# Two-step lag between weight transposes and gather matmuls on the tensor engine, and per-quarter tap reductions on the vector engine

A Trainium2 kernel in raw Bass, reviewed for correctness before it was run.

## The reference

~~~python
import numpy as np
import jax
import jax.numpy as jnp
def _softmax(x, axis=-1):
    return jax.nn.softmax(x, axis=axis)
def _gelu(x):
    return jax.nn.gelu(x, approximate=True)
def _silu(x):
    return jax.nn.silu(x)
def _sigmoid(x):
    return jax.nn.sigmoid(x)
def _layernorm(x, axis=-1, eps=1e-05):
    m = jnp.mean(x, axis=axis, keepdims=True)
    v = jnp.var(x, axis=axis, keepdims=True)
    return (x - m) / jnp.sqrt(v + eps)
def _scatter_add(tgt, idx, src, axis=0):
    return tgt.at[idx].add(src)
def _segment_sum(src, seg, n):
    return jax.ops.segment_sum(src, seg, n)
kernel_name = 'mk_metaformer_d1_conv_nhwc256_r4_212c16'
def setup_inputs(seed: int=0):
    np.random.seed(seed)
    _w = jnp.asarray
    def _rec_inputs():
        import jax
        import jax.numpy as jnp
        _gk = jax.random.key(seed)
        x = 7.22e-05 + 1 * jax.random.normal(jax.random.fold_in(_gk, 1), (8, 16, 16, 64), jnp.float32)
        return x
    x = _rec_inputs()
    def _L0_conv_setup():
        import jax, jax.numpy as jnp
        import numpy as np
        B, H, W, C = (8, 16, 16, 64)
        G, K = (8, 3)
        GC = C // G
        K2 = K * K
        KD = 3
        OFFSET_SCALE = 1.0
        PAD = (K - 1) // 2
        EPS = 1e-06
        def _bilinear_gather(xg, px, py, Hp, Wp):
            x0 = jnp.floor(px)
            y0 = jnp.floor(py)
            wx1 = px - x0
            wy1 = py - y0
            x0i = x0.astype(jnp.int32)
            y0i = y0.astype(jnp.int32)
            def corner(xi, yi, wgt):
                valid = (xi >= 0) & (xi < Wp) & (yi >= 0) & (yi < Hp)
                idx = jnp.clip(yi, 0, Hp - 1) * Wp + jnp.clip(xi, 0, Wp - 1)
                v = jnp.take_along_axis(xg, idx[..., None], axis=2)
                return v * (wgt * valid)[..., None]
            return corner(x0i, y0i, (1 - wx1) * (1 - wy1)) + corner(x0i + 1, y0i, wx1 * (1 - wy1)) + corner(x0i, y0i + 1, (1 - wx1) * wy1) + corner(x0i + 1, y0i + 1, wx1 * wy1)
        key = jax.random.key(seed)
        ks = jax.random.split(key, 8)
        def r(k, shp, s):
            return jax.random.normal(k, shp, jnp.float32) * s
        return {'inputs': jax.random.normal(ks[0], (B, H, W, C), jnp.float32), 'w_in': r(ks[1], (C, C), 0.02), 'b_in': jnp.zeros((C,), jnp.float32), 'dw_kernel': r(ks[2], (KD, KD, 1, C), 0.1), 'dw_bias': jnp.zeros((C,), jnp.float32), 'ln_gamma': jnp.ones((C,), jnp.float32), 'ln_beta': jnp.zeros((C,), jnp.float32), 'w_off': r(ks[3], (C, 2 * G * K2), 0.01), 'b_off': jnp.zeros((2 * G * K2,), jnp.float32), 'w_mask': r(ks[4], (C, G * K2), 0.01), 'b_mask': jnp.zeros((G * K2,), jnp.float32), 'w_out': r(ks[5], (C, C), 0.02), 'b_out': jnp.zeros((C,), jnp.float32)}
    _L0_conv_all = _L0_conv_setup()
    _L0_conv_in = {k: v for k, v in _L0_conv_all.items() if k in ('w_in', 'b_in', 'dw_kernel', 'dw_bias', 'ln_gamma', 'ln_beta', 'w_off', 'b_off', 'w_mask', 'b_mask', 'w_out', 'b_out')}
    del _L0_conv_all
    def _L0_ffn_setup():
        import jax, jax.numpy as jnp
        import numpy as np
        TOP_K = 2
        LN_EPS = 1e-05
        key = jax.random.key(seed)
        ks = jax.random.split(key, 8)
        B, S, D, E, H = (16, 256, 64, 8, 256)
        x = jax.random.normal(ks[0], (B, S, D), dtype=jnp.float32)
        Wr = jax.random.normal(ks[1], (D, E), dtype=jnp.float32) * 0.1
        br = jnp.zeros((E,), dtype=jnp.float32)
        ln_g = jnp.ones((E, D), dtype=jnp.float32)
        ln_b = jnp.zeros((E, D), dtype=jnp.float32)
        W1 = jax.random.normal(ks[2], (E, D, H), dtype=jnp.float32) * (1.0 / np.sqrt(D))
        b1 = jnp.zeros((E, H), dtype=jnp.float32)
        W2 = jax.random.normal(ks[3], (E, H, D), dtype=jnp.float32) * (1.0 / np.sqrt(H))
        b2 = jnp.zeros((E, D), dtype=jnp.float32)
        return {'x': x, 'Wr': Wr, 'br': br, 'ln_g': ln_g, 'ln_b': ln_b, 'W1': W1, 'b1': b1, 'W2': W2, 'b2': b2}
    _L0_ffn_all = _L0_ffn_setup()
    _L0_ffn_in = {k: v for k, v in _L0_ffn_all.items() if k in ('Wr', 'br', 'ln_g', 'ln_b', 'W1', 'b1', 'W2', 'b2')}
    del _L0_ffn_all
    return {'x': x, 'L0_conv_w_in': _L0_conv_in['w_in'], 'L0_conv_b_in': _L0_conv_in['b_in'], 'L0_conv_dw_kernel': _L0_conv_in['dw_kernel'], 'L0_conv_dw_bias': _L0_conv_in['dw_bias'], 'L0_conv_ln_gamma': _L0_conv_in['ln_gamma'], 'L0_conv_ln_beta': _L0_conv_in['ln_beta'], 'L0_conv_w_off': _L0_conv_in['w_off'], 'L0_conv_b_off': _L0_conv_in['b_off'], 'L0_conv_w_mask': _L0_conv_in['w_mask'], 'L0_conv_b_mask': _L0_conv_in['b_mask'], 'L0_conv_w_out': _L0_conv_in['w_out'], 'L0_conv_b_out': _L0_conv_in['b_out'], 'L0_ffn_Wr': _L0_ffn_in['Wr'], 'L0_ffn_br': _L0_ffn_in['br'], 'L0_ffn_ln_g': _L0_ffn_in['ln_g'], 'L0_ffn_ln_b': _L0_ffn_in['ln_b'], 'L0_ffn_W1': _L0_ffn_in['W1'], 'L0_ffn_b1': _L0_ffn_in['b1'], 'L0_ffn_W2': _L0_ffn_in['W2'], 'L0_ffn_b2': _L0_ffn_in['b2']}
def reference(x, L0_conv_w_in, L0_conv_b_in, L0_conv_dw_kernel, L0_conv_dw_bias, L0_conv_ln_gamma, L0_conv_ln_beta, L0_conv_w_off, L0_conv_b_off, L0_conv_w_mask, L0_conv_b_mask, L0_conv_w_out, L0_conv_b_out, L0_ffn_Wr, L0_ffn_br, L0_ffn_ln_g, L0_ffn_ln_b, L0_ffn_W1, L0_ffn_b1, L0_ffn_W2, L0_ffn_b2):
    import jax
    import jax.numpy as jnp
    def _L0_conv_ref(inputs, w_in, b_in, dw_kernel, dw_bias, ln_gamma, ln_beta, w_off, b_off, w_mask, b_mask, w_out, b_out):
        import jax, jax.numpy as jnp
        import numpy as np
        B, H, W, C = (8, 16, 16, 64)
        G, K = (8, 3)
        GC = C // G
        K2 = K * K
        KD = 3
        OFFSET_SCALE = 1.0
        PAD = (K - 1) // 2
        EPS = 1e-06
        def _bilinear_gather(xg, px, py, Hp, Wp):
            x0 = jnp.floor(px)
            y0 = jnp.floor(py)
            wx1 = px - x0
            wy1 = py - y0
            x0i = x0.astype(jnp.int32)
            y0i = y0.astype(jnp.int32)
            def corner(xi, yi, wgt):
                valid = (xi >= 0) & (xi < Wp) & (yi >= 0) & (yi < Hp)
                idx = jnp.clip(yi, 0, Hp - 1) * Wp + jnp.clip(xi, 0, Wp - 1)
                v = jnp.take_along_axis(xg, idx[..., None], axis=2)
                return v * (wgt * valid)[..., None]
            return corner(x0i, y0i, (1 - wx1) * (1 - wy1)) + corner(x0i + 1, y0i, wx1 * (1 - wy1)) + corner(x0i, y0i + 1, (1 - wx1) * wy1) + corner(x0i + 1, y0i + 1, wx1 * wy1)
        x_proj = inputs @ w_in + b_in
        x1 = jax.lax.conv_general_dilated(inputs, dw_kernel, (1, 1), 'SAME', dimension_numbers=('NHWC', 'HWIO', 'NHWC'), feature_group_count=C) + dw_bias
        mu = jnp.mean(x1, -1, keepdims=True)
        var = jnp.mean(jnp.square(x1 - mu), -1, keepdims=True)
        x1 = (x1 - mu) * jax.lax.rsqrt(var + EPS) * ln_gamma + ln_beta
        x1 = jax.nn.gelu(x1, approximate=False)
        offset = (x1 @ w_off + b_off).reshape(B, H, W, G, K2, 2)
        mask = jax.nn.softmax((x1 @ w_mask + b_mask).reshape(B, H, W, G, K2), axis=-1)
        ky, kx = jnp.meshgrid(jnp.arange(K) - PAD, jnp.arange(K) - PAD, indexing='ij')
        kx = kx.reshape(-1).astype(jnp.float32)
        ky = ky.reshape(-1).astype(jnp.float32)
        px = (PAD + jnp.arange(W, dtype=jnp.float32))[None, None, :, None, None] + (kx + offset[..., 0]) * OFFSET_SCALE
        py = (PAD + jnp.arange(H, dtype=jnp.float32))[None, :, None, None, None] + (ky + offset[..., 1]) * OFFSET_SCALE
        Hp, Wp = (H + 2 * PAD, W + 2 * PAD)
        x_pad = jnp.pad(x_proj, ((0, 0), (PAD, PAD), (PAD, PAD), (0, 0)))
        xg = x_pad.reshape(B, Hp * Wp, G, GC).transpose(0, 2, 1, 3)
        N = H * W * K2
        pxf = px.transpose(0, 3, 1, 2, 4).reshape(B, G, N)
        pyf = py.transpose(0, 3, 1, 2, 4).reshape(B, G, N)
        samp = _bilinear_gather(xg, pxf, pyf, Hp, Wp).reshape(B, G, H, W, K2, GC)
        maskg = mask.transpose(0, 3, 1, 2, 4)
        out = jnp.sum(samp * maskg[..., None], axis=4)
        out = out.transpose(0, 2, 3, 1, 4).reshape(B, H, W, C)
        return out @ w_out + b_out
    def _L0_ffn_ref(x, Wr, br, ln_g, ln_b, W1, b1, W2, b2):
        import jax, jax.numpy as jnp
        import numpy as np
        TOP_K = 2
        LN_EPS = 1e-05
        B, S, D = x.shape
        N = B * S
        xt = x.reshape(N, D)
        logits = xt @ Wr + br
        probs = jax.nn.softmax(logits, axis=-1)
        top_p, top_idx = jax.lax.top_k(probs, TOP_K)
        weights = top_p / top_p.sum(axis=-1, keepdims=True)
        mu = xt.mean(axis=-1, keepdims=True)
        var = ((xt - mu) ** 2).mean(axis=-1, keepdims=True)
        xn = (xt - mu) * jax.lax.rsqrt(var + LN_EPS)
        xe = xn[None, :, :] * ln_g[:, None, :] + ln_b[:, None, :]
        h = jax.nn.gelu(jnp.einsum('end,edh->enh', xe, W1) + b1[:, None, :], approximate=False)
        y = jnp.einsum('enh,ehd->end', h, W2) + b2[:, None, :]
        y_tok = jnp.transpose(y, (1, 0, 2))
        sel = jnp.take_along_axis(y_tok, top_idx[:, :, None], axis=1)
        out = (weights[:, :, None] * sel).sum(axis=1)
        return out.reshape(B, S, D)
    def _gn(v, G=32, eps=1e-05):
        B_, H_, W_, C_ = v.shape
        g = v.reshape(B_, H_, W_, G, C_ // G)
        m = jnp.mean(g, axis=(1, 2, 4), keepdims=True)
        s = jnp.var(g, axis=(1, 2, 4), keepdims=True)
        return ((g - m) / jnp.sqrt(s + eps)).reshape(v.shape)
    def _ln_c(v, eps=1e-06):
        m = jnp.mean(v, axis=-1, keepdims=True)
        s = jnp.var(v, axis=-1, keepdims=True)
        return (v - m) / jnp.sqrt(s + eps)
    def _ln_t(v, eps=1e-05):
        m = jnp.mean(v, axis=-1, keepdims=True)
        s = jnp.var(v, axis=-1, keepdims=True)
        return (v - m) / jnp.sqrt(s + eps)
    def _to_tokens(v):
        B_, H_, W_, C_ = v.shape
        return v.reshape(B_, H_ * W_, C_)
    def _from_tokens(t, like):
        return t.reshape(like.shape)
    x = x + _L0_conv_ref(_ln_c(x), L0_conv_w_in, L0_conv_b_in, L0_conv_dw_kernel, L0_conv_dw_bias, L0_conv_ln_gamma, L0_conv_ln_beta, L0_conv_w_off, L0_conv_b_off, L0_conv_w_mask, L0_conv_b_mask, L0_conv_w_out, L0_conv_b_out)
    t = _to_tokens(x)
    t = t + _L0_ffn_ref(_ln_t(t), L0_ffn_Wr, L0_ffn_br, L0_ffn_ln_g, L0_ffn_ln_b, L0_ffn_W1, L0_ffn_b1, L0_ffn_W2, L0_ffn_b2)
    x = _from_tokens(t, x)
    return x
_drawn_inputs = setup_inputs
def setup_inputs(seed=0):
    import zlib
    import numpy as np
    out = dict(_drawn_inputs(seed))
    spreads = {'L0_conv_b_in': (0.0, 0.27),
     'L0_conv_dw_bias': (0.0, 2.0),
     'L0_conv_ln_gamma': (1.0, 0.6),
     'L0_conv_ln_beta': (0.0, 2.0),
     'L0_conv_b_off': (0.0, 2.0),
     'L0_conv_b_out': (0.0, 0.1),
     'L0_ffn_br': (0.0, 0.1),
     'L0_ffn_ln_g': (1.0, 0.2),
     'L0_ffn_ln_b': (0.0, 0.1),
     'L0_ffn_b1': (0.0, 0.1),
     'L0_ffn_b2': (0.0, 0.1)}
    factors = {'L0_conv_dw_kernel': 23.092, 'L0_conv_w_off': 22.519}
    for name, (base, spread) in spreads.items():
        noise = np.random.default_rng([zlib.crc32(name.encode()), seed]).standard_normal(out[name].shape)
        drawn = base * np.exp(spread * noise) if base else spread * noise
        out[name] = jnp.asarray(drawn.astype(out[name].dtype))
    for name, factor in factors.items():
        out[name] = (out[name] * factor).astype(out[name].dtype)
    return out
~~~

## The kernel before

This version passed the check below.

Parts that the change does not touch are left out, as marked.

~~~python
from contextlib import ExitStack
import concourse.bass as bass
from concourse import mybir
F32 = mybir.dt.float32
F16 = mybir.dt.float16
ALU = mybir.AluOpType
ACT = mybir.ActivationFunctionType
AX = mybir.AxisListType
P = 128
B, H, W, C = 8, 16, 16, 64
G, K2 = 8, 9
GC = C // G
Q = G // 2
S = G * K2
TILES = B * H * W // P
PAIRS = B // 2
TP = TILES // PAIRS
HW = H * W
CELLS, LOC = 4, 5
KC = H * CELLS
NV = GC * 2 * LOC
NP = Q * K2
TR = 4
NG = NP // TR
PB = 6
NBK = NP // PB
WC = 3
SC = S // WC
E, HID = 8, 256
HC = HID // P
HR = 4
DR = 3
W_SCALE = 2.0 ** 8
V_SCALE = 2.0 ** 6
LINKS = 41
PE_IN = [18, 19, 20, 21, 22, 23, 24, 25] + [26, 27, 28, 29, 30, 31, 32, 33]
ACT_UNIT = [20, 20, 21, 22, 23, 24, 25, 26] + [27, 28, 29, 30, 31, 32, 33, 34]
PE_OUT = [21, 21, 22, 23, 24, 25, 26, 27] + [30, 30, 31, 31, 32, 33, 34, 35]
def first(i):
    return isinstance(i, int) and i == 0
def last(i):
    return isinstance(i, int) and i == PAIRS - 1
CI = {}
_at = 0
for _name, _n in (("ident", P), ("ubase", S), ("vbase", 2 * S), ("pix", H), ("loc", LOC), ("thr", CELLS - 1),
                  ("before", E * E), ("mhalf", 4)):
    CI[_name] = (_at, _at + _n)
    _at += _n
NCONST = _at
def build(nc, x, affine, taps, dw_bias, vectors, W1, b1, W2, b2, table, out):
    x_d = x.rearrange("b h w c -> (b h w) c").rearrange("(t p) c -> p t c", p=P)
    out_d = out.rearrange("b h w c -> (b h w) c").rearrange("(t p) c -> p t c", p=P)
    with ExitStack() as ctx:
        def sb(name, shape, dtype=F32):
            return ctx.enter_context(nc.sbuf_tensor(name, shape, dtype))
        def bank(name):
            return ctx.enter_context(nc.psum_tensor(name, [P, 512], F32))
        def sem(name):
            return ctx.enter_context(nc.semaphore(name))
        const = sb("const", [P, NCONST])
        x_tok = sb("x_tok", [P, TILES, C])
        aff = sb("aff", [C + 1, 2 * C + 3 * S + E])
        w_in_s = aff[:, 0:C]
        w_out_s = aff[:, C:2 * C]
        w_om = aff[:, 2 * C:2 * C + 3 * S]
        w_r = aff[:, 2 * C + 3 * S:]
        dw_diag = sb("dw_diag", [C + 1, K2, C])
        vec = sb("vec", [C, 2 + E + E * (C + 1)])
        gam = vec[:, 0:1]
        bet = vec[:, 1:2]
        lng_t = vec[:, 2:2 + E]
        lnb_col = vec[:, 2 + E:].rearrange("c (e m) -> c e m", e=E)
        w1_s = sb("w1_s", [C + 1, E * HID])
        w2_s = sb("w2_s", [P, E * HC, C])
        b2_bc = sb("b2_bc", [P, E * C])
        ident = const[:, CI["ident"][0]:CI["ident"][1]]
        before = const[:, CI["before"][0]:CI["before"][1]]
        mhalf = const[:, CI["mhalf"][0]:CI["mhalf"][1]]
        pix = const[:, CI["pix"][0]:CI["pix"][1]].unsqueeze(1)
        loc = const[:, CI["loc"][0]:CI["loc"][1]].unsqueeze(1)
        thr = const[:, CI["thr"][0]:CI["thr"][1]].unsqueeze(1)
        ubase = const[:, CI["ubase"][0]:CI["ubase"][1]].rearrange("p (q k g) -> p q k g", q=Q, g=2)
        vbase = [const[:, CI["vbase"][0] + h * S:CI["vbase"][0] + (h + 1) * S]
                 .rearrange("p (q k g) -> p q k g", q=Q, g=2) for h in range(2)]
        ln_sum = [sb(f"ln_sum{n}", [P, TP]) for n in range(4)]
        ln_mean = [sb(f"ln_mean{n}", [P, TP]) for n in range(4)]
        ln_ss = [sb(f"ln_ss{n}", [P, TP]) for n in range(4)]
        ln_var = [sb(f"ln_var{n}", [P, TP]) for n in range(4)]
        ln_rstd = [sb(f"ln_rstd{n}", [P, TP]) for n in range(4)]
# ... lines 90 to 116 left out
        wk_t = [sb(f"wk_t{r}", [P, TR, P]) for r in range(3)]
        prod = [sb(f"prod{r}", [P, NP, GC, 2 * LOC]) for r in range(2)]
        dw_bc = prod[0][0:C, :, :, :].rearrange("p n c l -> p (n c l)")[:, 0:K2 * C]
        w1_raw = prod[1][0:C, :, :, :].rearrange("p n c l -> p (n c l)")[:, 0:E * HID]
        samp = sb("samp", [P, TP, G, GC])
        samp_t = sb("samp_t", [C + 1, TP * P])
        x2 = sb("x2", [P, TP, C])
# ... lines 124 to 190 left out
        s_ga = sem("s_ga")
        s_ga_rd = sem("s_ga_rd")
        s_samp = sem("s_samp")
        s_sT = sem("s_sT")
# ... lines 195 to 213 left out
        N_X, N_TAB, N_WA, N_WD = 16, 16, 16 * 4, 16 * 4
        block = ctx.enter_context(nc.Block())
        @block.sync
        def _(sp):
            sp.dma_start(x_tok[:], x_d).then_inc(s_x, 16)
            sp.dma_start(const[:], table).then_inc(s_tab, 16)
            sp.dma_start(dw_bc, taps.to_broadcast([C, K2 * C])).then_inc(s_wa, 16)
            sp.dma_start(aff[:], affine).then_inc(s_wa, 16)
            sp.dma_start(vec[:], vectors).then_inc(s_wa, 16)
            sp.wait_ge(s_zero, 1)
            sp.dma_start(dw_diag[C:C + 1, K2 // 2, :], dw_bias).then_inc(s_wa, 16)
            sp.dma_start(w1_raw, W1).then_inc(s_wd, 16)
            sp.dma_start(w1_s[C:C + 1, :], b1).then_inc(s_wd, 16)
# ... lines 227 to 233 left out
        def _(pool):
# ... lines 235 to 256 left out
            def body(j, has_a, has_d):
                for c in range(TP * WC):
                    if c == 0:
                        pool.wait_ge(s_hlo, TP * (j + 1))
                        pool.wait_ge(s_oneh, j + 1)
                    if c >= 2 or not first(j):
                        pool.wait_ge(s_tr, j * (TP * NG) + (c - 1) * (NG // WC))
                    pool.tensor_tensor(wk[c % 2][:],
                                       hat_y[:, bass.ds(j % 2, 1), c * SC:(c + 1) * SC, :].rearrange("p o s y -> p (o s) y")
# ... lines 266 to 268 left out
                                       ALU.mult).then_inc(s_wk, 1)
                    if c == 1 and has_a:
                        rstd(0, j + 2)
                    if c == 2 and has_d:
                        rstd(2, j)
                    if c == 3 and has_a:
                        rstd(1, j + 2)
                    if c == 3 and has_d:
                        rstd(3, j)
                    if has_a and c >= 8:
                        hat_low(j + 1, c - 8)
            rstd(0, 1)
# ... lines 281 to 290 left out
        def _(dve):
# ... lines 292 to 296 left out
            def moments(n, src, eps, read=None):
                link(dve.tensor_reduce(ln_sum[n][:], src, axis=AX.X, op=ALU.add))
                link(dve.tensor_scalar(ln_mean[n][:], ln_sum[n][:], 1.0 / C, None, ALU.mult))
                ins = dve.tensor_tensor(ln_xc[n][:], src, ln_mean[n][:].unsqueeze(2).to_broadcast([P, TP, C]), ALU.subtract)
# ... lines 301 to 305 left out
                link(dve.tensor_tensor(ln_sq[:], ln_xc[n][:], ln_xc[n][:], ALU.mult))
                link(dve.tensor_reduce(ln_ss[n][:], ln_sq[:], axis=AX.X, op=ALU.add))
                dve.tensor_scalar(ln_var[n][:], ln_ss[n][:], 1.0 / C, eps, ALU.mult, ALU.add).then_inc(s_var[n], 1)
            def normalise(n, dst, count, done):
                dve.wait_ge(s_rstd[n], count)
# ... lines 311 to 324 left out
                        src = m_ps[3 - 3 * i][g * KC:(g + 1) * KC, 0:LOC * C].rearrange("p (l q g c) -> p g q c l", l=LOC, q=Q, g=2)
                        lo, hi = (v[g * KC:(g + 1) * KC, bass.ds(2 * a + i, 1), :, :, g, :]
                                  .rearrange("p o q c l -> p (o q) c l") for v in (v_lo, v_hi))
                        ins = dve.tensor_tensor(lo, src[:, g, :, :, :], hi, ALU.subtract)
                ins.then_inc(s_vlo, 1)
            def coordinates(a):
                dve.wait_ge(s_om, a + 1)
                for t in range(TP):
                    off = om_tile(t)[:, 0:2 * S].rearrange("p (q g k o) -> p q k g o", q=Q, g=2, k=K2)
                    dve.tensor_tensor(u[:, t, :].rearrange("p (q k g) -> p q k g", q=Q, g=2), off[:, :, :, :, 0],
                                      ubase, ALU.add)
                    dve.tensor_tensor(v[:, t, :].rearrange("p (q k g) -> p q k g", q=Q, g=2), off[:, :, :, :, 1],
                                      vbase[t % 2], ALU.add)
                    ins = dve.tensor_reduce(mx[:, t, :], om_tile(t)[:, 2 * S:3 * S].rearrange("p (g k) -> p g k", k=K2),
                                            axis=AX.X, op=ALU.max)
                link(ins)
                for t in range(TP):
                    ins = dve.tensor_tensor(es[:, t, :].rearrange("p (q k g) -> p q k g", q=Q, g=2),
                                            om_tile(t)[:, 2 * S:3 * S].rearrange("p (q g k) -> p q k g", q=Q, g=2),
                                            mx[:, t, :].rearrange("p (q g) -> p q g", g=2).unsqueeze(2)
                                            .to_broadcast([P, Q, K2, 2]), ALU.subtract)
                ins.then_inc(s_es, 1)
            def cells(a):
                uf = u[:].rearrange("p t s -> p (t s)").unsqueeze(2)
                link(dve.tensor_tensor(past[:, :, 1:CELLS], uf.to_broadcast([P, TP * S, CELLS - 1]),
                                       thr.to_broadcast([P, TP * S, CELLS - 1]), ALU.is_ge))
                if not first(a):
                    dve.wait_ge(s_wk, (a - 1) * (TP * WC))
                dve.tensor_tensor(onehot[:, bass.ds(a % 2, 1), :, :].rearrange("p o s c -> p (o s) c"), past[:, :, 0:CELLS],
                                  past[:, :, 1:CELLS + 1], ALU.subtract).then_inc(s_oneh, 1)
                link(dve.tensor_reduce(cell[:], past[:, :, 1:CELLS], axis=AX.X, op=ALU.add))
                link(dve.scalar_tensor_tensor(uloc[:], cell[:], -4.0, u[:].rearrange("p t s -> p (t s)"),
                                              ALU.mult, ALU.add))
                dve.tensor_tensor(dl[:], uloc[:].unsqueeze(2).to_broadcast([P, TP * S, LOC]),
                                  loc.to_broadcast([P, TP * S, LOC]), ALU.subtract).then_inc(s_dl, 1)
            def row_distance(a, t):
                if t >= DR or not first(a):
                    dve.wait_ge(s_hlo, TP * a + (t - DR if t >= DR else 0) + (1 if t >= DR else 0))
                dve.tensor_tensor(dv[t % DR][:], v[:, t, :].unsqueeze(2).to_broadcast([P, S, H]),
                                  pix.to_broadcast([P, S, H]), ALU.subtract).then_inc(s_dv, 1)
            def tap_weights(a):
                dve.wait_ge(s_ex, a + 1)
                exv = ex[:].rearrange("p t (q k g) -> p (t q) k g", q=Q, g=2)
                link(dve.tensor_reduce(esum[:], exv.rearrange("p q k g -> p q g k"), axis=AX.X, op=ALU.add))
                link(dve.reciprocal(rsum[:], esum[:]))
                link(dve.tensor_tensor(mask.rearrange("p (q k g) -> p q k g", k=K2, g=2), exv,
                                       rsum[:].unsqueeze(2).to_broadcast([P, TP * Q, K2, 2]), ALU.mult))
                dve.wait_ge(s_hx, a + 1)
                dve.tensor_tensor(wx[:, bass.ds(a % 2, 1), :, :].rearrange("p o n (g l) -> p (o n g) l", l=LOC),
                                  dl[:], mask.unsqueeze(2).to_broadcast([P, TP * S, LOC]),
                                  ALU.mult).then_inc(s_wx, 1)
            def weigh(j, t, n):
                dve.wait_ge(s_ga, j * (TP * NG) + t * NG + -(-(n + 1) * PB // TR))
                dve.tensor_tensor(
                    prod[t % 2][:, n * PB:(n + 1) * PB, :, :],
                    ga_ps[n % 2][:, 0:PB * NV].rearrange("p (n c l) -> p n c l", n=PB, c=GC),
                    wx[:, bass.ds(j % 2, 1), t * NP + n * PB:t * NP + (n + 1) * PB, :].rearrange("p o n l -> p (o n) l")
                    .unsqueeze(2).to_broadcast([P, PB, GC, 2 * LOC]), ALU.mult).then_inc(s_ga_rd, 1)
            def tile_sum(j, t):
                dve.wait_ge(s_ga_rd, j * (TP * NBK) + (t + 1) * NBK)
                if t == 0 and not first(j):
                    dve.wait_ge(s_sT, j)
                for q in range(Q):
                    ins = dve.tensor_reduce(
                        samp[:, t, 2 * q:2 * q + 2, :],
                        prod[t % 2][:, q * K2:(q + 1) * K2, :, :].rearrange("p k c (g l) -> p g c k l", g=2),
                        axis=AX.XY, op=ALU.add)
                if t == TP - 1:
                    ins.then_inc(s_samp, 1)
            def residual(d, weighed=None):
                dve.wait_ge(s_proj, d + 1)
                if last(d):
                    dve.wait_ge(s_out, 2 * d)
                else:
                    dve.wait_ge(s_ga_rd, weighed)
                dve.tensor_tensor(x2[:], m_ps[1][:, 0:TP * C].rearrange("p (t c) -> p t c", c=C),
                                  x_tok[:, bass.ds(d * TP, TP), :], ALU.add).then_inc(s_x2, 1)
                dve.wait_ge(s_x2, d + 1)
                moments(2, x2[:], 1e-5)
            def inner_norm(d):
                normalise(2, z[:], d + 1, s_z)
                dve.wait_ge(s_z, d + 1)
                moments(3, z[:], 1e-5)
            def route(d):
                dve.wait_ge(s_lg, d + 1)
                dve.tensor_copy(lg[:], m_ps[1][:, 0:TP * E].rearrange("p (t e) -> p t e", e=E)).then_inc(s_lg_rd, 1)
                dve.wait_ge(s_lg_rd, d + 1)
                link(dve.tensor_reduce(lmax[:], lg[:], axis=AX.X, op=ALU.max))
                dve.tensor_tensor(le[:], lg[:], lmax[:].unsqueeze(2).to_broadcast([P, TP, E]),
                                  ALU.subtract).then_inc(s_le, 1)
                for t in range(TP):
                    other = lg[:, t, :].unsqueeze(1).to_broadcast([P, E, E])
                    own = lg[:, t, :].unsqueeze(2).to_broadcast([P, E, E])
                    dve.tensor_tensor(cmp_gt[:, t, :, :], other, own, ALU.is_gt)
                    ins = dve.tensor_tensor(cmp_eq[:, t, :, :], other, own, ALU.is_equal)
                link(ins)
                link(dve.tensor_tensor(cmp_eq[:].rearrange("p t i j -> p t (i j)"), cmp_eq[:].rearrange("p t i j -> p t (i j)"),
                                       before.unsqueeze(1).to_broadcast([P, TP, E * E]), ALU.mult))
                dve.tensor_reduce(rank[:], cmp_gt[:], axis=AX.X, op=ALU.add)
                link(dve.tensor_reduce(rank_eq[:], cmp_eq[:], axis=AX.X, op=ALU.add))
                link(dve.tensor_tensor(rank[:], rank[:], rank_eq[:], ALU.add))
                link(dve.tensor_scalar(top[:], rank[:], 2.0, None, ALU.is_lt))
            def expert_weights(d):
                dve.wait_ge(s_lx, d + 1)
                link(dve.tensor_tensor(ptop[:], lx[:], top[:], ALU.mult))
                link(dve.tensor_reduce(psm[:], ptop[:], axis=AX.X, op=ALU.add))
                link(dve.reciprocal(prs[:], psm[:]))
                link(dve.tensor_tensor(wexp[:], ptop[:], prs[:].unsqueeze(2).to_broadcast([P, TP, E]), ALU.mult))
            def combine(d, i):
                dve.wait_ge(s_yt, 2 * d + i + 1)
                for t in range(2):
                    ins = dve.tensor_tensor(yb[:, t * E:(t + 1) * E, :],
                                            m_ps[2 + t][:, :].rearrange("p (e c) -> p e c", c=C),
                                            b2_bc[:].rearrange("p (e c) -> p e c", c=C), ALU.add)
                ins.then_inc(s_y_rd, 1)
                dve.wait_ge(s_y_rd, 2 * d + i + 1)
                wv = wexp[:, 2 * i:2 * i + 2, :].rearrange("p t e -> p (t e)").unsqueeze(2)
                link(dve.tensor_tensor(yb[:], yb[:],
                                       wv.to_broadcast([P, 2 * E, C]), ALU.mult))
                link(dve.tensor_reduce(ysum[:], yb[:].rearrange("p (t e) c -> p t c e", e=E), axis=AX.X, op=ALU.add))
                dve.tensor_tensor(out_s[:, bass.ds(d * TP + 2 * i, 2), :], ysum[:], x2[:, 2 * i:2 * i + 2, :], ALU.add).then_inc(s_out, 1)
            def body(j, has_a, has_d):
                dve.wait_ge(s_wx, j + 1)
                for m in range(TP * NBK):
                    if has_a:
                        if m == 0:
                            input_moments(j + 1)
                        if m == 2:
                            normalise(0, xn[:], j + 2, s_xn)
                        if m == 5:
                            conv_moments(j + 1)
                        if m == 7:
                            image_low(j + 1)
                        if m == 8:
                            normalise(1, x1n[:], j + 2, s_x1n)
                        if m == 12:
                            coordinates(j + 1)
                        if m == 13:
                            cells(j + 1)
                        if m in (14, 15, 16, 17):
                            row_distance(j + 1, m - 14)
                        if m == 18:
                            tap_weights(j + 1)
                    if has_d:
                        if m == 3:
                            residual(j - 1, j * (TP * NBK) + 3)
                        if m == 5:
                            inner_norm(j - 1)
                        if m == 7:
                            normalise(3, zn[:], j, s_zn)
                        if m == 9:
                            route(j - 1)
                        if m == 11:
                            expert_weights(j - 1)
                        if m == 19:
                            combine(j - 1, 0)
                    weigh(j, m // NBK, m % NBK)
                    if m % NBK == NBK - 1:
                        tile_sum(j, m // NBK)
                if has_d:
                    combine(j - 1, 1)
            dve.wait_ge(s_x, N_X)
            input_moments(0)
            dve.wait_ge(s_tab, N_TAB)
            dve.wait_ge(s_wa, N_WA)
            dve.tensor_tensor(dw_diag[0:C, :, :], ident[0:C, 0:C].unsqueeze(1).to_broadcast([C, K2, C]),
                              dw_bc.rearrange("p (k c) -> p k c", c=C), ALU.mult).then_inc(s_dwd, 1)
            dve.tensor_scalar(w_in_s, w_in_s, V_SCALE, None, ALU.mult).then_inc(s_win, 1)
            dve.wait_ge(s_zero, 3)
            normalise(0, xn[:], 1, s_xn)
            conv_moments(0)
            image_low(0)
            normalise(1, x1n[:], 1, s_x1n)
            coordinates(0)
            cells(0)
            row_distance(0, 0)
            row_distance(0, 1)
            tap_weights(0)
            row_distance(0, 2)
            row_distance(0, 3)
            dve.wait_ge(s_wd, N_WD)
            for e in range(E):
                dve.tensor_scalar(w1_s[0:C, e * HID:(e + 1) * HID], w1_raw[:, e * HID:(e + 1) * HID],
                                  lng_t[:, e:e + 1], None, ALU.mult)
            dve.wait_ge(s_lnb_ps, 1)
            for n in range(4):
                ins = dve.tensor_tensor(w1_s[C:C + 1, n * 512:(n + 1) * 512], m_ps[n][C:C + 1, :],
                                        w1_s[C:C + 1, n * 512:(n + 1) * 512], ALU.add)
            ins.then_inc(s_w1, 1)
            body(0, True, False)
            before_loop, chain[1] = chain[1], 0
            with dve.Fori(1, PAIRS - 1) as j:
                chain[0] = (j - 1) * LINKS + before_loop
                body(j, True, True)
            assert chain[1] == LINKS, chain[1]
            chain[0], chain[1] = before_loop + (PAIRS - 2) * LINKS, 0
            body(PAIRS - 1, False, True)
            residual(PAIRS - 1)
            inner_norm(PAIRS - 1)
            normalise(3, zn[:], PAIRS, s_zn)
            route(PAIRS - 1)
            expert_weights(PAIRS - 1)
            combine(PAIRS - 1, 0)
            combine(PAIRS - 1, 1)
        @block.scalar
        def _(act):
            act.wait_ge(s_zero, 3)
            act.wait_ge(s_wa, N_WA)
            def pad_image(a):
                act.wait_ge(s_xnT, a + 1)
                if not first(a):
                    act.wait_ge(s_vps, a)
                src = m_ps[0][0:C, :].rearrange("c (i y x) -> c i y x", i=2, y=H)
                for dx in range(3):
                    lo, hi = max(0, 1 - dx), min(W, W + 1 - dx)
                    ins = act.copy(xpad[0:C, dx, :, 1:H + 1, lo:hi], src[:, :, :, lo + dx - 1:hi + dx - 1])
                ins.then_inc(s_xpad, 1)
# ... lines 542 to 560 left out
            def hat_rows(a, t):
                act.wait_ge(s_dv, a * TP + t + 1)
                act.activation(dv[t % DR][:], dv[t % DR][:], ACT.Abs).then_inc(s_absv, 1)
                act.wait_ge(s_absv, a * TP + t + 1)
                if t == 0 and not first(a):
                    act.wait_ge(s_wk, (a - 1) * (TP * WC))
                act.activation(dv[t % DR][:], dv[t % DR][:], ACT.Relu, bias=W_SCALE, scale=-W_SCALE).then_inc(s_hat, 1)
# ... lines 568 to 594 left out
            def body(j, has_a, has_d):
                for n in range(TP * NG):
                    act.wait_ge(s_tr, j * (TP * NG) + n + 1)
                    if n >= 3 or not first(j):
                        act.wait_ge(s_ga, j * (TP * NG) + n - 2)
                    act.copy(wk_t[n % 3][:], tr_ps[n % 2][:, :].rearrange("p (n m) -> p n m", n=TR)).then_inc(s_wkt, 1)
                    if has_d:
# ... lines 602 to 651 left out
        def _(pe):
# ... lines 653 to 667 left out
            def convolve(a):
                pe.wait_ge(s_xpad, a + 1)
                for t in range(TP):
                    y0 = (t % 2) * (H // 2)
                    for k in range(K2):
                        dy, dx = k // 3, k % 3
                        ins = pe.matmul(m_ps[2][:, t * C:(t + 1) * C],
                                        xpad[:, dx, t // 2, y0 + dy:y0 + dy + H // 2, :].rearrange("c y x -> c (y x)"),
                                        dw_diag[:, k, :], start=(k == 0), stop=(k == K2 - 1))
                ins.then_inc(s_conv, 1)
            def project_in(a):
# ... lines 679 to 685 left out
            def conv_t(a, d=None):
                if d is not None:
                    pe.wait_ge(s_znt, d + 1)
                pe.wait_ge(s_x1n, a + 1)
# ... lines 690 to 697 left out
            def transpose_weights(j, n):
                e = n % NG
                per = NG // WC
                c = (n // NG) * WC + e // per
                if e % per == 0:
                    pe.wait_ge(s_wk, j * (TP * WC) + c + 1)
                if n >= 2 or not first(j):
                    pe.wait_ge(s_wkt, j * (TP * NG) + n - 1)
                src = wk[c % 2][:].rearrange("p (n g) y x -> p n (g y x)", g=2)
                for i in range(TR):
                    ins = pe.transpose(tr_ps[n % 2][:, i * P:(i + 1) * P], src[:, (e % per) * TR + i, :], ident)
                ins.then_inc(s_tr, 1)
            def gather(j, n):
                pe.wait_ge(s_wkt, j * (TP * NG) + n + 1)
                t, e = n // NG, n % NG
                for i in range(TR):
                    p = e * TR + i
                    bk = t * NBK + p // PB
                    if p % PB == 0 and (bk >= 2 or not first(j)):
                        pe.wait_ge(s_ga_rd, j * (TP * NBK) + bk - 1)
                    v_h, v_l = (v[:, bass.ds(2 * j + t // 2, 1), p // K2, :, :, :].rearrange("p b c g l -> p (b c g l)")
                                for v in (v_hi, v_lo))
                    w_l, w_h = (wk_t[n % 3][:, i, :].bitcast(F16)[:, h::2] for h in range(2))
                    for w, v, st, sp in ((w_h, v_h, True, False), (w_h, v_l, False, False), (w_l, v_h, False, True)):
                        ins = pe.matmul(ga_ps[bk % 2][:, (p % PB) * NV:(p % PB + 1) * NV], w, v, start=st, stop=sp)
                ins.then_inc(s_ga, 1)
            def samples_t(d):
                pe.wait_ge(s_samp, d + 1)
                transposes(samp[:].rearrange("p t g c -> p t (g c)"), m_ps[1]).then_inc(s_sT, 1)
            def project_out(d):
                pe.wait_ge(s_st, d + 1)
                for t in range(TP):
                    ins = pe.matmul(m_ps[1][:, t * C:(t + 1) * C], samp_t[:, t * P:(t + 1) * P], w_out_s,
                                    start=True, stop=True)
                ins.then_inc(s_proj, 1)
            def router_t(d):
                pe.wait_ge(s_z, d + 1)
                transposes(z, m_ps[1]).then_inc(s_zT, 1)
            def router(d):
                pe.wait_ge(s_zt, d + 1)
                for t in range(TP):
                    ins = pe.matmul(m_ps[1][:, t * E:(t + 1) * E], z_t[:, t * P:(t + 1) * P], w_r, start=True, stop=True)
                ins.then_inc(s_lg, 1)
            def experts_t(d, images):
                pe.wait_ge(s_vlo, images)
                pe.wait_ge(s_zn, d + 1)
                transposes(zn, m_ps[0]).then_inc(s_znT, 1)
            def expert_in(d, n):
                if n == 0:
                    pe.wait_ge(s_znt, d + 1)
                if n == 1:
                    pe.wait_ge(s_lg_rd, d + 1)
                if n >= 2:
                    pe.wait_ge(s_ht, d * (2 * E) + n - 1)
                i, e = n // E, n % E
                for a in range(HC):
                    c0 = e * HID + a * P
                    ins = pe.matmul(m_ps[n % 2][:, a * 2 * P:(a + 1) * 2 * P], w1_s[:, c0:c0 + P],
                                    zn_t[:, i * 2 * P:(i + 1) * 2 * P], start=True, stop=True)
                ins.then_inc(s_h, 1)
            def expert_out(d, n, last_es):
                i, e = n // E, n % E
                pe.wait_ge(s_ht, d * (2 * E) + n + 1)
                if n == 0:
                    pe.wait_ge(s_es, last_es)
                if n == E:
                    pe.wait_ge(s_y_rd, 2 * d + 1)
                rows, c0 = (e % 2) * C, (e // 2 % 2) * 2 * P
                for a in range(HC):
                    ins = pe.matmul(m_ps[2 + e // 4][rows:rows + C, c0:c0 + 2 * P], w2_s[:, e * HC + a, :],
                                    h_t[n % HR][:, a, :], start=(a == 0), stop=(a == HC - 1))
                ins.then_inc(s_y_mm, 1)
            def outputs_t(d, i):
                pe.wait_ge(s_ysb, 2 * d + i + 1)
                for t in range(2):
                    for e in range(E // 2):
                        ins = pe.transpose(m_ps[2 + t][:, e * P:(e + 1) * P], y_sb[:, e, t * P:(t + 1) * P], ident)
                ins.then_inc(s_yt, 1)
            def body(j, has_a, has_d):
                for n in range(TP * NG):
                    transpose_weights(j, n)
                    if n > 0:
                        gather(j, n - 1)
                    elif not first(j):
                        gather(j - 1, TP * NG - 1)
                    if has_d:
                        if n == 1:
                            samples_t(j - 1)
                        if n == 3:
                            project_out(j - 1)
                        if n == 9:
                            router_t(j - 1)
                        if n == 11:
                            router(j - 1)
                        if n == 12:
                            experts_t(j - 1, j + 2 if has_a else PAIRS)
                    if has_a:
                        if n == 4:
                            input_t(j + 1)
                        if n == 6:
                            convolve(j + 1)
                        if n == 7:
                            project_in(j + 1)
                        if n == 14:
                            conv_t(j + 1, j - 1 if has_d else None)
                        if n == 16:
                            offsets(j + 1)
                    if has_d:
                        for unit in range(2 * E):
                            if n == PE_IN[unit]:
                                expert_in(j - 1, unit)
                            if n == PE_OUT[unit]:
                                expert_out(j - 1, unit, j + 2 if has_a else PAIRS)
                        if n == 28:
                            outputs_t(j - 1, 0)
                if has_d:
                    outputs_t(j - 1, 1)
            input_t(0)
            convolve(0)
            project_in(0)
            conv_t(0)
            offsets(0)
            pe.wait_ge(s_wd, N_WD)
            pe.wait_ge(s_es, 1)
            for e in range(E):
                ins = pe.matmul(m_ps[e // 2][0:C + 1, (e % 2) * HID:(e % 2 + 1) * HID], lnb_col[:, e, :],
                                w1_raw[:, e * HID:(e + 1) * HID], start=True, stop=True)
            ins.then_inc(s_lnb_ps, 1)
            pe.wait_ge(s_w1, 1)
            body(0, True, False)
            with pe.Fori(1, PAIRS - 1) as j:
                body(j, True, True)
            body(PAIRS - 1, False, True)
            gather(PAIRS - 1, TP * NG - 1)
            samples_t(PAIRS - 1)
            project_out(PAIRS - 1)
            router_t(PAIRS - 1)
            router(PAIRS - 1)
            experts_t(PAIRS - 1, PAIRS)
            for i in range(2):
                for n in range(E + 2):
                    if n < E:
                        expert_in(PAIRS - 1, i * E + n)
                    if n >= 2:
                        expert_out(PAIRS - 1, i * E + n - 2, PAIRS)
                outputs_t(PAIRS - 1, i)
def layout(inputs):
    import numpy as np
    f = lambda n: np.ascontiguousarray(inputs[n])
    c = lambda n: f("L0_conv_" + n)
    m = lambda n: f("L0_ffn_" + n)
    with_bias = lambda w, b: np.concatenate([w, b[None, :]], 0)
    lnb = np.zeros((C, E, C + 1), np.float32)
    lnb[:, :, C] = m("ln_b").T
    return {
        "x": f("x"),
        "affine": np.concatenate([with_bias(c("w_in"), c("b_in")), with_bias(c("w_out"), c("b_out")),
                                  with_bias(c("w_off"), c("b_off")), with_bias(c("w_mask"), c("b_mask")),
                                  with_bias(m("Wr"), m("br"))], 1),
        "taps": c("dw_kernel").reshape(1, K2 * C),
        "dw_bias": c("dw_bias").reshape(1, C),
        "vectors": np.concatenate([c("ln_gamma")[:, None], c("ln_beta")[:, None], m("ln_g").T, lnb.reshape(C, -1)], 1),
        "W1": m("W1").transpose(1, 0, 2).reshape(C, E * HID),
        "b1": m("b1").reshape(1, E * HID),
        "W2": m("W2").reshape(E * HC, P, C).transpose(1, 0, 2).reshape(P, E * HC * C),
        "b2": m("b2").reshape(1, E * C),
        "table": shape_table(),
    }
def shape_table():
    import numpy as np
    tab = np.zeros((P, NCONST), np.float32)
    put = lambda name, a: tab.__setitem__((slice(None), slice(*CI[name])), a)
    p = np.arange(P)[:, None]
    k = np.arange(K2)
    tap = lambda a: np.broadcast_to(a[:, None, :, None], (P, Q, K2, 2)).reshape(P, S)
    put("ident", np.eye(P))
    put("ubase", tap(p % W + k % 3 - 1))
    put("vbase", np.concatenate([tap(h * (H // 2) + p // W + k // 3 - 1) for h in range(2)], 1))
    put("pix", np.arange(H))
    put("loc", np.arange(LOC) - 1)
    put("thr", 4 * np.arange(1, CELLS) - 1)
    put("before", (np.arange(E)[None, :] < np.arange(E)[:, None]).reshape(1, -1))
    put("mhalf", -0.5)
    return tab
def kernel(**inputs):
    import numpy as _np
    import concourse.bacc as _bacc
    from concourse import mybir as _mybir
    from concourse.bass_utils import run_bass_kernel_spmd as _run
    nc = _bacc.Bacc("TRN2", target_bir_lowering=False, num_devices=1)
    arrays, args = {}, []
    for name, a in layout(inputs).items():
        a = _np.ascontiguousarray(a)
        arrays[f"in_{name}"] = a
        args.append(nc.dram_tensor(f"in_{name}", a.shape, _mybir.dt.from_np(a.dtype), kind="ExternalInput").ap())
    args.append(nc.dram_tensor("out_dram", (B, H, W, C), F32, kind="ExternalOutput").ap())
# ... lines 894 to 897 left out
~~~

## The change

The tensor engine now runs two weight transposes ahead of the gather matmuls instead of one, so the ScalarE copy out of `tr_ps` has a full step to land before its gather needs it. The last `LAG` gathers of a pair move into the first steps of the next pair, or into the tail after the final pair. On the vector engine the four-reduction burst `tile_sum` is split into `tap_sum`. Each quarter of a tile is then reduced as soon as the PSUM groups holding its nine taps have been weighed.

~~~diff
--- before.py
+++ after.py
@@ -27,8 +27,9 @@
 WC = 3
 SC = S // WC
 E, HID = 8, 256
 HC = HID // P
+LAG = 2
 HR = 4
 DR = 3
 W_SCALE = 2.0 ** 8
 V_SCALE = 2.0 ** 6
@@ -379,18 +380,17 @@
                     prod[t % 2][:, n * PB:(n + 1) * PB, :, :],
                     ga_ps[n % 2][:, 0:PB * NV].rearrange("p (n c l) -> p n c l", n=PB, c=GC),
                     wx[:, bass.ds(j % 2, 1), t * NP + n * PB:t * NP + (n + 1) * PB, :].rearrange("p o n l -> p (o n) l")
                     .unsqueeze(2).to_broadcast([P, PB, GC, 2 * LOC]), ALU.mult).then_inc(s_ga_rd, 1)
-            def tile_sum(j, t):
-                dve.wait_ge(s_ga_rd, j * (TP * NBK) + (t + 1) * NBK)
-                if t == 0 and not first(j):
+            def tap_sum(j, t, q):
+                dve.wait_ge(s_ga_rd, j * (TP * NBK) + t * NBK + -(-(q + 1) * K2 // PB))
+                if t == 0 and q == 0 and not first(j):
                     dve.wait_ge(s_sT, j)
-                for q in range(Q):
-                    ins = dve.tensor_reduce(
-                        samp[:, t, 2 * q:2 * q + 2, :],
-                        prod[t % 2][:, q * K2:(q + 1) * K2, :, :].rearrange("p k c (g l) -> p g c k l", g=2),
-                        axis=AX.XY, op=ALU.add)
-                if t == TP - 1:
+                ins = dve.tensor_reduce(
+                    samp[:, t, 2 * q:2 * q + 2, :],
+                    prod[t % 2][:, q * K2:(q + 1) * K2, :, :].rearrange("p k c (g l) -> p g c k l", g=2),
+                    axis=AX.XY, op=ALU.add)
+                if t == TP - 1 and q == Q - 1:
                     ins.then_inc(s_samp, 1)
             def residual(d, weighed=None):
                 dve.wait_ge(s_proj, d + 1)
                 if last(d):
@@ -478,10 +478,11 @@
                             expert_weights(j - 1)
                         if m == 19:
                             combine(j - 1, 0)
                     weigh(j, m // NBK, m % NBK)
-                    if m % NBK == NBK - 1:
-                        tile_sum(j, m // NBK)
+                    for q in range(Q):
+                        if m % NBK == -(-(q + 1) * K2 // PB) - 1:
+                            tap_sum(j, m // NBK, q)
                 if has_d:
                     combine(j - 1, 1)
             dve.wait_ge(s_x, N_X)
             input_moments(0)
@@ -775,12 +776,12 @@
                 ins.then_inc(s_yt, 1)
             def body(j, has_a, has_d):
                 for n in range(TP * NG):
                     transpose_weights(j, n)
-                    if n > 0:
-                        gather(j, n - 1)
+                    if n >= LAG:
+                        gather(j, n - LAG)
                     elif not first(j):
-                        gather(j - 1, TP * NG - 1)
+                        gather(j - 1, TP * NG + n - LAG)
                     if has_d:
                         if n == 1:
                             samples_t(j - 1)
                         if n == 3:
@@ -827,9 +828,10 @@
             body(0, True, False)
             with pe.Fori(1, PAIRS - 1) as j:
                 body(j, True, True)
             body(PAIRS - 1, False, True)
-            gather(PAIRS - 1, TP * NG - 1)
+            for n in range(TP * NG - LAG, TP * NG):
+                gather(PAIRS - 1, n)
             samples_t(PAIRS - 1)
             project_out(PAIRS - 1)
             router_t(PAIRS - 1)
             router(PAIRS - 1)
~~~

## The check

The check is the build for the chip, then a run in the instruction-level simulator with its race detector on. The run must end, and the outputs must be finite and agree with the reference within bounds. The ways it can end:

A. it passes
B. a data race: two accesses to the same memory (SBUF, PSUM or DRAM) that nothing orders, a PSUM bank conflict among them
C. a semaphore race: a wait that different increments can meet, or an increment or clear that is not ordered with a wait and can change what the wait sees
D. deadlock or hang: instructions wait on each other for ever, whether the build finds the cycle, the simulator stops, or the run times out
E. NaN or inf turns up in an output or on the way
F. wrong values: finite, but they differ from the reference by more than the check allows
G. a read of memory that was never written or still holds another tile's data, or an access out of bounds
H. the build refuses the kernel: no space, an operand or instruction that the hardware rules do not allow, or a check of the builder such as low-precision accumulation
I. the chip stops the program with an error

## The review, before the run

Constants: TP=4, NG=9 (36 PE steps per body), NBK=6 (24 weighs per body), PB=6, TR=4, three `wk_t` buffers, two `tr_ps` banks and two `ga_ps` banks.

**Rings at LAG=2.** PE order is T0, T1, T2, G0, T3, G1, and so on.
- T_n waits for `s_wkt` n-1, which is copy n-2, so the two `tr_ps` banks are safe at any lag.
- Copy n waits for T_n and for `s_ga` n-2, which is G_{n-3}. That gather is issued at step n-1, before T_n, so there is no cycle.
- `wk_t[n % 3]` is reused only after G_{n-3}. Three buffers suffice.
- `wk` depends only on `s_tr`, and its waits are unchanged.
- `v_hi` and `v_lo` are indexed by image without a modulo, so late gathers meet no overwrite.

**Trip boundaries.** Body 0 issues G0..G33. Each later body issues `gather(j - 1, TP * NG + n - LAG)` for n=0,1, which is G34 and G35. The tail loop issues 34 and 35 of pair 3. Every gather is issued once and in order, so the `s_ga` totals hold. G34 contains p=30 and carries its `s_ga_rd` wait of 22 within its own pair. 36 % 3 = 0 keeps the ring aligned.

**Deadlock by lateness.** DVE work placed before weigh m needs the last gather of weigh m-1, which now issues at PE step g+2. Within a step, the gather precedes the other PE work.
- `samples_t` at step 1 needs weigh 23 of the previous pair, hence G35. G35 issues at step 1, just before it.
- `input_t` at step 4 needs DVE m=2, hence G2 at step 4.
- `router_t` at step 9 needs m=5, hence G7 at step 9.
- `experts_t` at step 12 needs m=7, hence G10 at step 12.
- `conv_t` at step 14 needs m=8, hence G11 at step 13.
- `expert_out` unit 0 at step 21 needs `s_es` (m=12), hence G17 at step 19.
- `expert_out` unit 8 at step 30 needs `s_y_rd` from `combine` at m=19, hence weigh 18 and G28 at step 30.

Five of these fit with no step to spare, but all fit.

**Pool chain.** T9 needs chunk 3, which follows `rstd(2, j)`; that needs m=3 and G4 at step 6. T12 needs chunk 4, behind m=5 and G7 at step 9. T27 needs chunk 9, behind `hat_low(j + 1, 0)`, m=14 and G20 at step 22. All are early enough.

**ACT chain, partly unseen.** G_g now follows the extra work of step g+1. G19 (for `s_dl`) therefore follows `expert_in` unit 2 at step 20, which waits for ACT unit 0 at position 20. The ACT hat on `dl` must come after that unit. Likewise `hat_rows` 1, 2 and 3 must not precede units 3, 4 and 6 at positions 22, 23 and 25. Placements on the earliest legal position would break. With a lag of one, PE placements in the same code left a step of slack, so this is probably fine. This place deserves the least trust.

**`tap_sum`.** The ceil expression gives 2, 3, 5, 6 weighs for q=0..3. The calls therefore fall after m%6 = 1, 2, 4, 5. Taps 0-8, 9-17, 18-26 and 27-35 lie inside groups 0-1, 1-2, 3-4 and 4-5, so each read is covered by its `s_ga_rd` wait.
- Reuse of `prod[t % 2]`: before weigh (t+2, 0), `tap_sum(t+1, 3)` waits for weigh (t+1, 5), which follows every reduction of tile t on the same engine.
- `samp`: the first write of a new pair, now at m=1, keeps `dve.wait_ge(s_sT, j)`. PE reaches that `samples_t` at step 1 with no need of DVE m≥1.
- `s_samp` still increments once per pair, on the last reduction.

**Other.** The `link` count stays 41, since `tap_sum` uses no link. Bank use, operand shapes, dtypes and reduction order per output are the same, so values and start/stop flags do not move. No uninitialised read is added.

Chances: A 87%, B 3%, C 1%, D 6%, E 0.5%, F 1%, G 0.5%, H 0.5%, I 0.5%.

Forecast: A.

## The result

The version passed the check.

## Why

The run passed. The version before, with a lag of one and a whole-tile reduction burst, passed too; no trial of a larger lag or of another reduction split is shown, so what follows rests on counting.

**Weight ring.** A body has 36 PE steps (TP=4, NG=9).
- At step n the order is T_n, then G_{n-2}.
- T_n waits for copy n-2 through `pe.wait_ge(s_wkt, j * (TP * NG) + n - 1)`, which keeps the two `tr_ps` banks apart.
- Copy n waits for G_{n-3} through `act.wait_ge(s_ga, j * (TP * NG) + n - 2)`. That gather is issued at step n-1, before T_n, so the three `wk_t` buffers suffice.

**Trip boundary.** `gather(j - 1, TP * NG + n - LAG)` issues G34 and G35 at steps 0 and 1 of the next body, and the tail loop issues them for the last pair.
- Each gather runs once and in order, so the `s_ga` totals are unchanged.
- In a later body, copies 0, 1 and 2 wait for G33, G34 and G35 of the previous pair. These are the last users of `wk_t[0]`, `wk_t[1]` and `wk_t[2]`.

**Tight places on PE.** At step 1 of body j, G35 of pair j-1 comes first and `samples_t(j - 1)` after it. DVE's weigh 23 needs that gather, and `pe.wait_ge(s_samp, d + 1)` needs the reduction behind weigh 23.

With LAG = 3 (not run), `samples_t` would still be in step 1 but G35 in step 2. PE would wait for `s_samp`, DVE would wait for `s_ga`, and the G35 that DVE needs would lie behind PE's own wait. Taken alone, this would stop the run at j = 1, the first loop trip. The next place listed would stop it sooner: `input_t(1)` in step 4 of body 0 would stand before G2 in step 5, provided that the left-out `input_t` waits for the `s_xn` raised at m = 2.

The same zero margin holds at four more places:
- `input_t`, step 4, behind G2;
- `router_t`, step 9, behind G7;
- `experts_t`, step 12, behind G10;
- `expert_out` unit 8, step 30, behind G28.

In all five the gather stands before the other work of its step. Issuing the gather at the end of the step would break them as well (not run).

**End of the body.** `outputs_t(j - 1, 1)` now precedes both G34 and G35. In the printed code, the DVE result that its bank reuse depends on comes from `combine(j - 1, 0)` at m = 19, which needs only G28.

**`tap_sum`.** `-(-(q + 1) * K2 // PB)` gives 2, 3, 5 and 6 groups, and nine taps per quarter lie inside those groups. The wait on `s_ga_rd` makes the products complete before the reduction reads them. Rounding down would give 1 group for q = 0, and taps 6 to 8 would be read stale or unwritten (not run).

`samp` is now first rewritten at m = 1 instead of m = 5. `dve.wait_ge(s_sT, j)` moved with that first write, and PE reaches `samples_t` without needing any weigh of pair j.

Reuse of `prod[t % 2]` two tiles later is ordered by the `s_ga_rd` wait in `tap_sum(t+1, 3)`. The weigh it waits for follows every reduction of tile t on the same engine.

**What is not settled.** Most of the ACT body is left out. Its unit that waits on `s_dl`, and `hat_rows` 1, 2 and 3, which wait on `s_dv`, have a narrower legal window with the later gathers. The pass says their places are legal, but not by what margin.

## On a chip

The pass shows neither a gain in speed nor the chip's real engine skew; nothing shown measures either. The Trainium skill's PSUM page says that two engines on one bank and quadrant at once raise an error, and here `s_ga`/`s_ga_rd` and `s_tr`/`s_wkt` order the reads and writes of `ga_ps` and `tr_ps` whatever the speed. The code gives no reason to expect the chip to differ because of this change, but no chip run is shown.

## The review in hindsight

The forecast was right. The deciding step was to turn each DVE position m into the gather it needs and then into the PE step that issues it. That showed five dependences with no step to spare, each with the gather ahead of its dependent in the same step. It also checked the boundary gathers and the group counts 2, 3, 5, 6 with real numbers.

One place that the review did not cover is `outputs_t(j - 1, 1)` at the end of the body, which G34 now falls behind. The printed lines close its DVE side, since the bank reuse there needs G28 at the latest; its wait on `s_ysb` goes through ACT lines that are left out, and there only the pass speaks.

Its doubt about the ACT order was well placed and could not be closed from the visible lines. The windows it derived for `hat_rows` against the expert units agree with the printed `ACT_UNIT`, `PE_IN` and `PE_OUT` tables.

## What to carry to other kernels

When a producer is moved later in a software pipeline, check more than its buffer ring. For every other wait on the same engine, find the latest moved instruction that it depends on through other engines, and confirm that it is issued earlier in code order, also across the loop boundary. When one reduction is split into early parts, recompute how many producer groups each part covers, rounded up, and move the guard on the output buffer to the new first write.
